# Semaphore thresholds in the hand-synchronised cross-attention plus FFN kernel: the constant-load count and the guard on reuse of the transposed activations

A Trainium2 kernel in raw Bass, reviewed for correctness before it was run.

## The reference

~~~python
import numpy as np
import jax
import jax.numpy as jnp
def _softmax(x, axis=-1):
    return jax.nn.softmax(x, axis=axis)
def _gelu(x):
    return jax.nn.gelu(x, approximate=True)
def _silu(x):
    return jax.nn.silu(x)
def _sigmoid(x):
    return jax.nn.sigmoid(x)
def _layernorm(x, axis=-1, eps=1e-05):
    m = jnp.mean(x, axis=axis, keepdims=True)
    v = jnp.var(x, axis=axis, keepdims=True)
    return (x - m) / jnp.sqrt(v + eps)
def _scatter_add(tgt, idx, src, axis=0):
    return tgt.at[idx].add(src)
def _segment_sum(src, seg, n):
    return jax.ops.segment_sum(src, seg, n)
kernel_name = 'mk_xattn_ffn_d1_seqx_r4_b64dce'
def setup_inputs(seed: int=0):
    np.random.seed(seed)
    _w = jnp.asarray
    def _rec_inputs():
        import jax
        import jax.numpy as jnp
        _rk = jax.random.key(seed)
        x = -0.0002928 + 1 * jax.random.normal(jax.random.fold_in(_rk, 1), (8, 512, 256), jnp.float32)
        _lenS = 512 - jax.random.randint(jax.random.fold_in(_rk, 7), (8,), 0, max(1, 512 // 4) + 1, jnp.int32)
        _lenS2 = 512 - jax.random.randint(jax.random.fold_in(_rk, 8), (8,), 0, max(1, 512 // 4) + 1, jnp.int32)
        _ctx_1024P = jax.random.normal(jax.random.fold_in(_rk, 11), (8, 16, 256), jnp.float32)
        _ctx_1024c = jax.random.dirichlet(jax.random.fold_in(_rk, 511), 0.3 * jnp.ones((16,), jnp.float32), (8, 512))
        _ctx_1024t = jnp.einsum('bsk,bkd->bsd', _ctx_1024c, _ctx_1024P)
        _ctx_1024t = _ctx_1024t * jax.lax.rsqrt(jnp.mean(jnp.square(_ctx_1024t)) + 1e-12) * 0.953939
        ctx_1024 = -1.39393e-06 + 0.999914 * (_ctx_1024t + 0.3 * jax.random.normal(jax.random.fold_in(_rk, 611), (8, 512, 256), jnp.float32))
        return (x, ctx_1024)
    x, ctx_1024 = _rec_inputs()
    def _L0_xattn_setup():
        import jax, jax.numpy as jnp
        import numpy as np
        import math
        NUM_HEADS = 16
        SIZE = 256
        HEAD_SIZE = SIZE // NUM_HEADS
        B, S = (2, 512)
        def _split_heads(x):
            b, s, _ = x.shape
            return x.reshape(b, s, NUM_HEADS, HEAD_SIZE).transpose(0, 2, 1, 3)
        key = jax.random.key(seed)
        ks = jax.random.split(key, 11)
        sc = 1.0 / math.sqrt(SIZE)
        inp = {'q': jax.random.normal(ks[0], (B, S, SIZE), dtype=jnp.float32), 'k': jax.random.normal(ks[1], (B, S, SIZE), dtype=jnp.float32), 'v': jax.random.normal(ks[2], (B, S, SIZE), dtype=jnp.float32), 'Wq': jax.random.normal(ks[3], (SIZE, SIZE), dtype=jnp.float32) * sc, 'bq': jax.random.normal(ks[4], (SIZE,), dtype=jnp.float32) * sc, 'Wk': jax.random.normal(ks[5], (SIZE, SIZE), dtype=jnp.float32) * sc, 'bk': jax.random.normal(ks[6], (SIZE,), dtype=jnp.float32) * sc, 'Wv': jax.random.normal(ks[7], (SIZE, SIZE), dtype=jnp.float32) * sc, 'bv': jax.random.normal(ks[8], (SIZE,), dtype=jnp.float32) * sc, 'Wo': jax.random.normal(ks[9], (SIZE, SIZE), dtype=jnp.float32) * sc, 'bo': jax.random.normal(ks[10], (SIZE,), dtype=jnp.float32) * sc}
        return inp
    _L0_xattn_all = _L0_xattn_setup()
    _L0_xattn_in = {k: v for k, v in _L0_xattn_all.items() if k in ('Wq', 'bq', 'Wk', 'bk', 'Wv', 'bv', 'Wo', 'bo')}
    del _L0_xattn_all
    def _L0_ffn_setup():
        import jax, jax.numpy as jnp
        import numpy as np
        NUM_GEMMS = 8
        HIDDEN = 256
        INTER = 1024
        key = jax.random.key(seed)
        k_x, k_w1, k_b1, k_w2, k_b2 = jax.random.split(key, 5)
        x = jax.random.normal(k_x, (8, 512, HIDDEN), dtype=jnp.float32)
        s1 = 1.0 / np.sqrt(HIDDEN)
        s2 = 1.0 / np.sqrt(INTER)
        W1 = jax.random.uniform(k_w1, (NUM_GEMMS, INTER, HIDDEN), jnp.float32, -s1, s1)
        b1 = jax.random.uniform(k_b1, (NUM_GEMMS, INTER), jnp.float32, -s1, s1)
        W2 = jax.random.uniform(k_w2, (NUM_GEMMS, HIDDEN, INTER), jnp.float32, -s2, s2)
        b2 = jax.random.uniform(k_b2, (NUM_GEMMS, HIDDEN), jnp.float32, -s2, s2)
        return {'x': x, 'W1': W1, 'b1': b1, 'W2': W2, 'b2': b2}
    _L0_ffn_all = _L0_ffn_setup()
    _L0_ffn_in = {k: v for k, v in _L0_ffn_all.items() if k in ('W1', 'b1', 'W2', 'b2')}
    del _L0_ffn_all
    return {'x': x, 'ctx_1024': ctx_1024, 'L0_xattn_Wq': _L0_xattn_in['Wq'], 'L0_xattn_bq': _L0_xattn_in['bq'], 'L0_xattn_Wk': _L0_xattn_in['Wk'], 'L0_xattn_bk': _L0_xattn_in['bk'], 'L0_xattn_Wv': _L0_xattn_in['Wv'], 'L0_xattn_bv': _L0_xattn_in['bv'], 'L0_xattn_Wo': _L0_xattn_in['Wo'], 'L0_xattn_bo': _L0_xattn_in['bo'], 'L0_ffn_W1': _L0_ffn_in['W1'], 'L0_ffn_b1': _L0_ffn_in['b1'], 'L0_ffn_W2': _L0_ffn_in['W2'], 'L0_ffn_b2': _L0_ffn_in['b2']}
def reference(x, ctx_1024, L0_xattn_Wq, L0_xattn_bq, L0_xattn_Wk, L0_xattn_bk, L0_xattn_Wv, L0_xattn_bv, L0_xattn_Wo, L0_xattn_bo, L0_ffn_W1, L0_ffn_b1, L0_ffn_W2, L0_ffn_b2):
    import jax
    import jax.numpy as jnp
    def _L0_xattn_ref(q, k, v, Wq, bq, Wk, bk, Wv, bv, Wo, bo):
        import jax, jax.numpy as jnp
        import numpy as np
        import math
        NUM_HEADS = 16
        SIZE = 256
        HEAD_SIZE = SIZE // NUM_HEADS
        B, S = (2, 512)
        def _split_heads(x):
            b, s, _ = x.shape
            return x.reshape(b, s, NUM_HEADS, HEAD_SIZE).transpose(0, 2, 1, 3)
        qh = _split_heads(q @ Wq.T + bq) / math.sqrt(HEAD_SIZE)
        kh = _split_heads(k @ Wk.T + bk)
        vh = _split_heads(v @ Wv.T + bv)
        scores = jnp.einsum('bhqd,bhkd->bhqk', qh, kh)
        attn = jax.nn.softmax(scores, axis=-1)
        ctx = jnp.einsum('bhqk,bhkd->bhqd', attn, vh)
        ctx = ctx.transpose(0, 2, 1, 3).reshape(q.shape[0], -1, SIZE)
        return ctx @ Wo.T + bo
    def _L0_ffn_ref(x, W1, b1, W2, b2):
        import jax, jax.numpy as jnp
        import numpy as np
        NUM_GEMMS = 8
        HIDDEN = 256
        INTER = 1024
        orig_shape = x.shape
        token_num = int(np.prod(orig_shape[:-1]))
        m = token_num // NUM_GEMMS
        xg = x.reshape(NUM_GEMMS, m, HIDDEN)
        h1 = jnp.einsum('gmh,goh->gmo', xg, W1) + b1[:, None, :]
        h2 = jnp.einsum('gmo,gho->gmh', h1, W2) + b2[:, None, :]
        return h2.reshape(orig_shape)
    x = x + _L0_xattn_ref(_layernorm(x, axis=-1), ctx_1024, ctx_1024, L0_xattn_Wq, L0_xattn_bq, L0_xattn_Wk, L0_xattn_bk, L0_xattn_Wv, L0_xattn_bv, L0_xattn_Wo, L0_xattn_bo)
    x = x + _L0_ffn_ref(_layernorm(x, axis=-1), L0_ffn_W1, L0_ffn_b1, L0_ffn_W2, L0_ffn_b2)
    return x
_drawn_inputs = setup_inputs
def setup_inputs(seed=0):
    import zlib
    import numpy as np
    out = dict(_drawn_inputs(seed))
    spreads = {}
    factors = {'L0_xattn_bq': 4.595, 'L0_xattn_bk': 8.0, 'L0_ffn_b1': 3.302, 'L0_ffn_b2': 3.791}
    for name, (base, spread) in spreads.items():
        noise = np.random.default_rng([zlib.crc32(name.encode()), seed]).standard_normal(out[name].shape)
        drawn = base * np.exp(spread * noise) if base else spread * noise
        out[name] = jnp.asarray(drawn.astype(out[name].dtype))
    for name, factor in factors.items():
        out[name] = (out[name] * factor).astype(out[name].dtype)
    return out
~~~

## The kernel before

This version deadlocked:

~~~text
DeadlockException: Deadlock detected!
simulate(): machine quiescent with 9 timeline(s) still parked — deadlock:
  core 0 I-2541: parked on SemWait { wait: SyncWait { sync_type: semaphore, id: 100, ant_name: Some("const_in"), wait_mode: sem_ge_imm, wait_value: Some(160), wait_reg: None }, receive_overhead_ns: 8 }
  core 0 I-2542: parked on DeviceAcquire { device: Engine { engine: Activation, component: WAIT_STAGE }, role: OTHER, parts: DeviceParts { mask: 65535, mode: 0 } }
  core 0 I-2544: parked on DeviceAcquire { device: Engine { engine: Activation, component: WAIT_STAGE }, role: OTHER, parts: DeviceParts { mask: 65535, mode: 0 } }
  core 0 I-2546: parked on DeviceAcquire { device: Engine { engine: Activation, component: WAIT_STAGE }, role: OTHER, parts: DeviceParts { mask: 65535, mode: 0 } }
  core 0 I-2549: parked on DeviceAcquire { device: Engine { engine: Activation, component: WAIT_STAGE }, role: OTHER, parts: DeviceParts { mask: 65535, mode: 0 } }
  core 0 I-3520: parked on SemWait { wait: SyncWait { sync_type: semaphore, id: 112, ant_name: Some("act_set"), wait_mode: sem_ge_imm, wait_value: Some(2), wait_reg: None }, receive_overhead_ns: 11 }
  core 0 I-445: parked on SemWait { wait: SyncWait { sync_type: semaphore, id: 112, ant_name: Some("act_set"), wait_mode: sem_ge_imm, wait_value: Some(2), wait_reg: None }, receive_overhead_ns: 12 }
[cut]
~~~

~~~python
from contextlib import ExitStack
import concourse.bass as bass
from concourse import mybir
F32 = mybir.dt.float32
F32R = mybir.dt.float32r
ALU = mybir.AluOpType
ACT = mybir.ActivationFunctionType
AX = mybir.AxisListType
P = 128
B = 8
S = 512
D = 256
H = 16
HD = D // H
INTER = 1024
C = S // P
F = D // P
OC = INTER // P
QUADS = H // 4
UNITS = QUADS * 16
LEAD = 24
EPS = 1e-5
SCALE = float(HD) ** -0.5
SLOTS = ((0, 0), (1, 0), (0, 1), (1, 1))
ZROW, MROW = 64, 96
KN, KS = MROW, MROW + 2
LAST = B - 1
def xattn_ffn(nc, x, ctxT, wqT, bq, wkT, bk, wvT, bv, woT, bo, w1, b1, w2T, b2, out):
    with ExitStack() as stack:
        def sb(name, shape, dt=F32):
            return stack.enter_context(nc.sbuf_tensor(name, shape, dt))
        def pb(name):
            return stack.enter_context(nc.psum_tensor(name, [P, S], F32))
        def sem(name):
            return stack.enter_context(nc.semaphore(name))
        ident = sb("ident", [P, P])
        ones = sb("ones", [P, P])
        half_lo = sb("half_lo", [P, 1])
        half_hi = sb("half_hi", [P, 1])
        neg_half = sb("neg_half", [P, C])
        neg_one = sb("neg_one", [P, S])
        wq_in = sb("wq_in", [P, F, D])
        wq = sb("wq", [P, F, D])
        wk = sb("wk", [P, F, D])
        wv = sb("wv", [P, F, D])
        wo = sb("wo", [P, F, D])
        bq_in = sb("bq_in", [P, 2])
        bqk = sb("bqk", [P, 2, 2])
        bv_all = sb("bv_all", [P, 2, D])
        bo_all = sb("bo_all", [P, D])
        x_in = sb("x_in", [P, C, D])
        x_bo_next = sb("x_bo_next", [P, C, D])
        x_bo = sb("x_bo", [P, C, D])
        ctx_in = sb("ctx_in", [P, F, S])
        normed = sb("normed", [P, C, D])
        normedT = sb("normedT", [P, F, S])
        stats = [sb(f"stats{i}", [P, C, 6]) for i in range(2)]
        mean_var = [sb(f"mean_var{i}", [P, C, 2]) for i in range(2)]
        var_eps = [sb(f"var_eps{i}", [P, C]) for i in range(2)]
        rstd = [sb(f"rstd{i}", [P, C]) for i in range(2)]
        hi = sb("hi", [P, 2, 2, S], F32R)
        lo = sb("lo", [P, 2, 2, S], F32R)
        qs = sb("qs", [P, H, S], F32R)
        ks = sb("ks", [P, H, S], F32R)
        v_nat = sb("v_nat", [P, C, D])
        vs = sb("vs", [P, C, H, 32])
        neg_max = sb("neg_max", [P, 2, 16])
        max_hi = sb("max_hi", [16, P], F32R)
        max_lo = sb("max_lo", [16, P], F32R)
        probs = [sb(f"probs{i}", [P, 4, S]) for i in range(2)]
        even_ctx = sb("even_ctx", [P, S])
        even_sum = sb("even_sum", [P, S])
        pair_ctx = sb("pair_ctx", [P, S])
        pair_sum = sb("pair_sum", [P, S])
        sum_here = sb("sum_here", [P, S])
        inv_sum = sb("inv_sum", [P, S])
        attnT = sb("attnT", [P, 2, S])
        y = sb("y", [P, C, D])
        y_b = sb("y_b", [P, C, D])
        res = sb("res", [P, C, D])
        w1_in = sb("w1_in", [P, OC, D])
        w2_in = sb("w2_in", [P, OC, D])
        b1_in = sb("b1_in", [P, OC])
        b2_in = sb("b2_in", [1, D])
        b2_part = sb("b2_part", [P, OC, D])
        b2_all = sb("b2_all", [P, D])
        w21 = sb("w21", [P, F, D])
        st_bank = [pb("st0"), pb("st1")]
        nat_bank = [pb("nat0"), pb("nat1")]
        pv_bank = [pb("pv0"), pb("pv1")]
        misc = [pb("misc0"), pb("misc1")]
        const_in = sem("const_in")
        x_loaded = sem("x_loaded")
        ctx_loaded = sem("ctx_loaded")
        ffn_loaded = sem("ffn_loaded")
        stacked = [sem(f"stacked{g}") for g in range(QUADS)]
        max_rows = sem("max_rows")
        stored = sem("stored")
        pool_set = sem("pool_set")
        dve_set = sem("dve_set")
        act_set = sem("act_set")
        st_done = sem("st_done")
        nat_done = sem("nat_done")
        pv_done = sem("pv_done")
        maxT_done = sem("maxT_done")
        xT_done = sem("xT_done")
        qk_done = sem("qk_done")
        v_done = sem("v_done")
        wo_done = sem("wo_done")
        b2_done = sem("b2_done")
        yT_done = sem("yT_done")
        z_done = sem("z_done")
        w21_done = sem("w21_done")
        exp_done = sem("exp_done")
        xT_ready = sem("xT_ready")
        yT_ready = sem("yT_ready")
        hi_ready = sem("hi_ready")
        even_out = sem("even_out")
        b2_ready = sem("b2_ready")
        w21_ready = sem("w21_ready")
        max_done = sem("max_done")
        lo_ready = sem("lo_ready")
        maxhi_ready = sem("maxhi_ready")
        max_ready = sem("max_ready")
        v_ready = sem("v_ready")
        odd_out = sem("odd_out")
        sum_ready = sem("sum_ready")
        y_ready = sem("y_ready")
        out_ready = sem("out_ready")
        stat_done = [sem("xstat_done"), sem("ystat_done")]
        aggr_done = [sem("xaggr_done"), sem("yaggr_done")]
        eps_done = [sem("xeps_done"), sem("yeps_done")]
        rstd_ready = [sem("xrstd_ready"), sem("yrstd_ready")]
        norm_ready = [sem("xnorm_ready"), sem("ynorm_ready")]
        v_stacked = sem("v_stacked")
        inv_ready = sem("inv_ready")
        attn_ready = sem("attn_ready")
        xbo_next_ready = sem("xbo_next_ready")
        xbo_ready = sem("xbo_ready")
        yb_ready = sem("yb_ready")
        b2_step = sem("b2_step")
        b2_part_ready = sem("b2_part_ready")
        passed = {e.engine: sem(f"passed_{n}") for e, n in
                  ((nc.sync, "sp"), (nc.vector, "dve"), (nc.gpsimd, "pool"))}
        CONSTS = 10 * 16
        def wait(eng, s, value):
            if not (isinstance(value, int) and value <= 0):
                eng.wait_ge(s, value)
        def wait_apart(eng, s, value):
            wait(eng, s, value)
            if not isinstance(value, int):
                eng.sem_inc(passed[eng.engine], 1)
        def turns(eng, turn):
            turn(0, False, True, True)
            with eng.Fori(1, B - 2) as b:
                turn(b, True, True, True)
            turn(B - 2, True, True, False)
            turn(B - 1, True, False, False)
        block = stack.enter_context(nc.Block())
        @block.sync
        def _(sp):
            def load_x(b):
                sp.dma_start(x_in[:, :, :], x[b].rearrange("(p c) d -> p c d", c=C)).then_inc(x_loaded, 16)
            def load_ctx(b):
                sp.dma_start(ctx_in[:, :, :], ctxT[b].rearrange("f p s -> p f s")).then_inc(ctx_loaded, 16)
            def load_ffn(b):
                sp.dma_start(w1_in[:, :, :], w1[b].rearrange("(p o) d -> p o d", o=OC)).then_inc(ffn_loaded, 16)
                sp.dma_start(w2_in[:, :, :], w2T[b].rearrange("(p o) d -> p o d", o=OC)).then_inc(ffn_loaded, 16)
                sp.dma_start(b1_in[:, :], b1[b].rearrange("(p o) -> p o", o=OC)).then_inc(ffn_loaded, 16)
                sp.dma_start(b2_in[:, :], b2[b].rearrange("(a d) -> a d", a=1)).then_inc(ffn_loaded, 16)
            def stack_quad(b, g):
                wait_apart(sp, lo_ready, 4 * b + 2 * (g // 2) + 2)
                wait_apart(sp, st_done, UNITS * (b - 1) + 16 * g + 16)
                rows = slice(64 * (g % 2), 64 * (g % 2) + 64)
                for s, halves in enumerate(SLOTS):
                    for which, dst in ((0, qs), (1, ks)):
                        src = (hi, lo)[halves[which]]
                        sp.dma_start(dst[16 * s:16 * s + 16, 4 * g:4 * g + 4, :].bitcast(F32),
                                     src[rows, which, g // 2, :].bitcast(F32)).then_inc(stacked[g], 16)
            def store_max(b, g):
                wait_apart(sp, max_ready, 4 * b + g + 1)
                wait_apart(sp, st_done, UNITS * (b - 1) + 16 * g + 16)
                for r, src in enumerate((max_hi, max_lo)):
                    dst = qs[MROW + r:MROW + r + 1, 4 * g:4 * g + 4, :].bitcast(F32)
                    sp.dma_start(dst.rearrange("a h (c t) -> a (h c) t", c=C),
                                 src[:, :].bitcast(F32)).then_inc(max_rows, 16)
            def store_out(b, half):
                wait_apart(sp, out_ready, 2 * b + half + 1)
                sp.dma_start(out[b].rearrange("(p c) d -> p c d", c=C)[:, 2 * half:2 * half + 2, :],
                             res[:, 2 * half:2 * half + 2, :]).then_inc(stored, 16)
            def turn(b, post, prep, load):
                if post:
                    stack_quad(b, 3)
                    wait_apart(sp, w21_done, b)
                    wait_apart(sp, b2_part_ready, b)
                    load_ffn(b)
                store_max(b, 1)
                if prep:
                    stack_quad(b + 1, 0)
                store_max(b, 2)
                if prep:
                    stack_quad(b + 1, 1)
                if load:
                    wait_apart(sp, norm_ready[0], 4 * (b + 2))
                    wait_apart(sp, xbo_next_ready, b + 2)
                    load_x(b + 2)
                    wait_apart(sp, v_done, 2 * (b + 2))
                    wait_apart(sp, qk_done, 4 * (b + 2))
                    load_ctx(b + 2)
                if post:
                    store_out(b - 1, 0)
                    store_out(b - 1, 1)
                store_max(b, 3)
                if prep:
                    stack_quad(b + 1, 2)
                    store_max(b + 1, 0)
            load_x(0)
            sp.dma_start(wq_in[:, :, :], wqT.rearrange("(f p) d -> p f d", p=P)).then_inc(const_in, 16)
            sp.dma_start(bq_in[:, :], bq).then_inc(const_in, 16)
            load_ctx(0)
            sp.dma_start(wk[:, :, :], wkT.rearrange("(f p) d -> p f d", p=P)).then_inc(const_in, 16)
            sp.dma_start(bqk[:, 1, :], bk).then_inc(const_in, 16)
            sp.dma_start(wv[:, :, :], wvT.rearrange("(f p) d -> p f d", p=P)).then_inc(const_in, 16)
            for i in range(2):
                sp.dma_start(bv_all[:, i, :], bv.partition_broadcast(P)).then_inc(const_in, 16)
            sp.dma_start(bo_all[:, :], bo.partition_broadcast(P)).then_inc(const_in, 16)
            sp.dma_start(wo[:, :, :], woT.rearrange("(f p) d -> p f d", p=P)).then_inc(const_in, 16)
            load_ffn(0)
            sp.wait_ge(dve_set, 8)
            for g in range(QUADS):
                stack_quad(0, g)
                if g == 0:
                    sp.wait_ge(norm_ready[0], 4)
                    sp.wait_ge(xbo_next_ready, 1)
                    load_x(1)
                    sp.wait_ge(v_done, 2)
                    sp.wait_ge(qk_done, 4)
                    load_ctx(1)
            store_max(0, 0)
            turns(sp, turn)
            store_out(LAST, 0)
            store_out(LAST, 1)
            sp.wait_ge(stored, 32 * B)
        @block.tensor
        def _(pe):
            mm = nc.tensor.matmul
            def nat(b, n):
                g, j, c = n // 16, n % 16 // 4, n % 4
                h = 4 * g + j
                if n % 16 == 0:
                    wait(pe, stacked[g], 128 * (b + 1))
                wait(pe, max_done, UNITS * b + n - 1)
                mm(nat_bank[n % 2][:, :], qs[0:KN, h, c * P:(c + 1) * P], ks[0:KN, h, :],
                   start=True, stop=True).then_inc(nat_done, 1)
            def st(b, u):
                g, kc, j = u // 16, u % 16 // 4, u % 4
                h = 4 * g + j
                if u % 16 == 0:
                    wait(pe, max_rows, 32 * (4 * b + g + 1))
                wait(pe, exp_done, UNITS * b + u - 1)
                mm(st_bank[u % 2][:, :], ks[0:KS, h, kc * P:(kc + 1) * P], qs[0:KS, h, :],
                   start=True, stop=True).then_inc(st_done, 1)
            def pv(b, n):
                g, kc = n // 4, n % 4
                if kc == 0:
                    wait(pe, v_stacked, 4 * b + g + 1)
                    if g % 2 == 0:
                        wait(pe, even_out, 2 * (2 * b + g // 2))
                    else:
                        wait(pe, odd_out, 2 * (2 * b + g // 2))
                wait(pe, exp_done, UNITS * b + 4 * n + 4)
                for j in range(4):
                    last = mm(pv_bank[g % 2][32 * j:32 * j + 32, :], vs[:, kc, 4 * g + j, :],
                              probs[n % 2][:, j, :], start=(kc == 0), stop=(kc == 3),
                              tile_position=(0, 32 * j), skip_group_check=True)
                last.then_inc(pv_done, 1)
            def transposeT(bank, f, done):
                for c in range(C):
                    last = nc.tensor.transpose(misc[bank][:, c * P:(c + 1) * P],
                                               normed[:, c, f * P:(f + 1) * P], ident[:, :])
                last.then_inc(done, 1)
            def xT(b, f, bank):
                wait(pe, norm_ready[0], 4 * b + 4)
                transposeT(bank, f, xT_done)
            def yT(b, f, bank):
                wait(pe, norm_ready[1], 4 * b + 4)
                transposeT(bank, f, yT_done)
            def maxT(b, g, bank):
                wait(pe, max_done, UNITS * b + 16 * g + 16)
                nc.tensor.transpose(misc[bank][0:16, 0:P], neg_max[:, g % 2, :],
                                    ident[:, :]).then_inc(maxT_done, 1)
            def qk(b, i, bank, f):
                which, m = i % 2, i // 2
                if which == 0:
                    wait(pe, xT_ready, 2 * b + 2)
                src, w = (normedT, wq) if which == 0 else (ctx_in, wk)
                last = mm(misc[bank][:, :], w[:, f, m * P:(m + 1) * P], src[:, f, :],
                          start=(f == 0), stop=(f == F - 1))
                if f == F - 1:
                    last.then_inc(qk_done, 1)
            def v(b, c, bank):
                if c == 0:
                    wait(pe, ctx_loaded, 16 * (b + 1))
                for f in range(F):
                    last = mm(misc[bank][:, (c % 2) * D:(c % 2 + 1) * D], ctx_in[:, f, c * P:(c + 1) * P],
                              wv[:, f, :], start=(f == 0), stop=(f == F - 1))
                if c % 2:
                    last.then_inc(v_done, 1)
            def wo_(b, c, bank):
                if c == 0:
                    wait(pe, attn_ready, 2 * b + 2)
                for f in range(F):
                    last = mm(misc[bank][:, (c % 2) * D:(c % 2 + 1) * D], attnT[:, f, c * P:(c + 1) * P],
                              wo[:, f, :], start=(f == 0), stop=(f == F - 1))
                if c % 2:
                    last.then_inc(wo_done, 1)
            def b2sum(b, bank):
                wait(pe, b2_part_ready, b + 1)
                mm(misc[bank][:, 0:D], ones[:, :], b2_part[:, 0, :], start=True, stop=True).then_inc(b2_done, 1)
            def z(b, c, bank):
                if c == 0:
                    wait(pe, yT_ready, 2 * b + 2)
                    wait(pe, w21_ready, b + 1)
                for f in range(F):
                    last = mm(misc[bank][:, (c % 2) * D:(c % 2 + 1) * D], normedT[:, f, c * P:(c + 1) * P],
                              w21[:, f, :], start=(f == 0), stop=(f == F - 1))
                if c % 2:
                    last.then_inc(z_done, 1)
            def w21_part(b, n, bank):
                f, o = n // OC, n % OC
                if n == 0:
                    wait(pe, ffn_loaded, 64 * (b + 1))
                last = mm(misc[bank][:, f * D:(f + 1) * D], w1_in[:, o, f * P:(f + 1) * P], w2_in[:, o, :],
                          start=(o == 0), stop=(o == OC - 1))
                if n == F * OC - 1:
                    last.then_inc(w21_done, 1)
            def jobs(b, u, post, prep):
                if prep:
                    if u == 6:
                        wait(pe, w21_ready, b)
                        wait(pe, v_ready, 2 * b + 2)
                    if u in (6, 7):
                        v(b + 1, u - 6, 0)
                    if u == 8:
                        wait(pe, max_ready, 4 * b + 1)
                    if u in (8, 9):
                        v(b + 1, u - 6, 1)
                if u == 10:
                    wait(pe, v_ready, 2 * b + 3 if prep else 0)
                    wait(pe, w21_ready, b)
                    maxT(b, 1, 0)
                if prep:
                    if u == 11:
                        wait(pe, v_ready, 2 * b + 4)
                        xT(b + 1, 0, 1)
                    if u == 12:
                        wait(pe, max_ready, 4 * b + 2)
                        xT(b + 1, 1, 0)
                if post:
                    if u == 14:
                        wait(pe, xT_ready, 2 * b + 3 if prep else 0)
                        wait(pe, max_ready, 4 * b + 1)
                    if u in (14, 15):
                        wo_(b - 1, u - 14, 1)
                    if u == 16:
                        wait(pe, xT_ready, 2 * b + 4 if prep else 0)
                        wait(pe, max_ready, 4 * b + 2)
                    if u in (16, 17):
                        wo_(b - 1, u - 14, 0)
                if prep:
                    if u == 18:
                        wait(pe, y_ready, 2 * b - 1 if post else 0)
                    if u in (18, 19):
                        qk(b + 1, 0, 1, u - 18)
                    if u == 20:
                        wait(pe, y_ready, 2 * b if post else 0)
                    if u in (20, 21):
                        qk(b + 1, 1, 0, u - 20)
                    if u == 22:
                        wait(pe, lo_ready, 4 * b + 5)
                    if u in (22, 23):
                        qk(b + 1, 2, 1, u - 22)
                    if u == 24:
                        wait(pe, lo_ready, 4 * b + 6)
                    if u in (24, 25):
                        qk(b + 1, 3, 0, u - 24)
                if u == 26:
                    wait(pe, lo_ready, 4 * b + 7 if prep else 0)
                    wait(pe, y_ready, 2 * b - 1 if post else 0)
                    maxT(b, 2, 1)
                if post:
                    if u == 28:
                        wait(pe, lo_ready, 4 * b + 8 if prep else 0)
                        wait(pe, y_ready, 2 * b)
                        b2sum(b - 1, 0)
                    if u == 30:
                        wait(pe, max_ready, 4 * b + 3)
                        yT(b - 1, 0, 1)
                    if u == 31:
                        wait(pe, b2_ready, b)
                        yT(b - 1, 1, 0)
                    if u in (33, 34):
                        z(b - 1, u - 33, 1)
                    if u in (35, 36):
                        z(b - 1, u - 33, 0)
                if u == 42:
                    wait(pe, out_ready, 2 * b - 1 if post else 0)
                    wait(pe, max_ready, 4 * b + 3)
                    maxT(b, 3, 1)
                if u == 43:
                    wait(pe, out_ready, 2 * b if post else 0)
                    wait(pe, lo_ready, 4 * b + 8 if prep else 0)
                if 43 <= u < 59:
                    w21_part(b, u - 43, 0)
                if u == 59 and prep:
                    wait(pe, max_ready, 4 * b + 4)
                    maxT(b + 1, 0, 1)
            def turn(b, post, prep, load):
                for u in range(UNITS):
                    st(b, u)
                    n = u + LEAD
                    if n < UNITS:
                        nat(b, n)
                    elif prep:
                        nat(b + 1, n - UNITS)
                    if u % 4 == 2:
                        if u > 4:
                            pv(b, u // 4 - 1)
                        elif post:
                            pv(b - 1, 15)
                    jobs(b, u, post, prep)
            pe.wait_ge(pool_set, 4)
            pe.wait_ge(dve_set, 8)
            pe.wait_ge(act_set, 2)
            xT(0, 0, 1)
            xT(0, 1, 0)
            pe.wait_ge(const_in, CONSTS)
            pe.wait_ge(ctx_loaded, 16)
            for i, bank in enumerate((1, 0, 1, 0)):
                if i >= 2:
                    pe.wait_ge(lo_ready, i - 1)
                for f in range(F):
                    qk(0, i, bank, f)
            for c in range(C):
                if c % 2 == 0:
                    pe.wait_ge(lo_ready, 4 if c == 0 else 3)
                v(0, c, c // 2)
            for n in range(LEAD):
                nat(0, n)
                if n == 18:
                    pe.wait_ge(v_ready, 2)
                    maxT(0, 0, 1)
            turns(pe, turn)
            pv(LAST, 15)
            pe.wait_ge(max_ready, 4 * B)
            wo_(LAST, 0, 1)
            wo_(LAST, 1, 1)
            pe.wait_ge(w21_ready, B)
            wo_(LAST, 2, 0)
            wo_(LAST, 3, 0)
            pe.wait_ge(y_ready, 2 * B)
            b2sum(LAST, 0)
            yT(LAST, 0, 1)
            pe.wait_ge(b2_ready, B)
            yT(LAST, 1, 0)
            for c in range(C):
                z(LAST, c, 1 - c // 2)
        @block.scalar
        def _(act):
            def exp(b, u):
                kc, j = u // 4, u % 4
                wait(act, st_done, UNITS * b + u + 1)
                if j == 0:
                    wait(act, pv_done, 16 * b + kc - 1)
                act.activation(probs[kc % 2][:, j, :], st_bank[u % 2][:, :], ACT.Exp).then_inc(exp_done, 1)
            def xT_copy(b, f, bank):
                wait(act, xT_done, 2 * b + f + 1)
                wait(act, z_done, 2 * (b - 2) + 2)
                wait(act, qk_done, 4 * (b - 1) + 3)
                act.activation(normedT[:, f, :], misc[bank][:, :], ACT.Copy).then_inc(xT_ready, 1)
            def yT_copy(b, f, bank, prep):
                wait(act, yT_done, 2 * b + f + 1)
                wait(act, qk_done, 4 * (b + 2) + 3 if prep else 0)
                wait(act, z_done, 2 * b)
                act.activation(normedT[:, f, :], misc[bank][:, :], ACT.Copy).then_inc(yT_ready, 1)
            def hi_half(b, i, bank):
                which, m = i % 2, i // 2
                wait(act, qk_done, 4 * b + i + 1)
                for g in (2 * m, 2 * m + 1):
                    wait(act, stacked[g], 128 * b)
                act.activation(hi[:, which, m, :], misc[bank][:, :], ACT.Identity,
                               bias=bqk[:, which, m:m + 1]).then_inc(hi_ready, 1)
            def even_quad(b, pair):
                n = 2 * b + pair
                wait(act, pv_done, 16 * b + 8 * pair + 4)
                wait(act, odd_out, 2 * n)
                act.activation(even_ctx[:, :], pv_bank[0][:, :], ACT.Copy,
                               scale=half_lo[:, 0:1]).then_inc(even_out, 1)
                act.activation(even_sum[:, :], pv_bank[0][:, :], ACT.Copy,
                               scale=half_hi[:, 0:1]).then_inc(even_out, 1)
            def b2_copy(b):
                wait(act, b2_done, b + 1)
                wait(act, yb_ready, b)
                act.activation(b2_all[:, :], misc[0][:, 0:D], ACT.Copy).then_inc(b2_ready, 1)
            def w21_copy(b):
                wait(act, w21_done, b + 1)
                wait(act, z_done, 2 * b)
                act.activation(w21[:, :, :], misc[0][:, :].rearrange("p (f d) -> p f d", f=F),
                               ACT.Copy).then_inc(w21_ready, 1)
            def turn(b, post, prep, load):
                for u in range(UNITS):
                    exp(b, u)
                    if prep:
                        if u == 12:
                            xT_copy(b + 1, 0, 1)
                        if u == 13:
                            xT_copy(b + 1, 1, 0)
                        if u in (20, 22, 24, 26):
                            i = (u - 20) // 2
                            hi_half(b + 1, i, 1 - i % 2)
                    if u in (20, 52):
                        even_quad(b, u // 32)
                    if post:
                        if u == 29:
                            b2_copy(b - 1)
                        if u in (31, 32):
                            f = u - 31
                            yT_copy(b - 1, f, 1 - f, prep)
                    if u == 60:
                        w21_copy(b)
            act.wait_ge(const_in, CONSTS)
            act.activation(wq[:, :, :], wq_in[:, :, :], ACT.Copy, scale=SCALE).then_inc(act_set, 1)
            act.activation(bqk[:, 0, :], bq_in[:, :], ACT.Copy, scale=SCALE).then_inc(act_set, 1)
            xT_copy(0, 0, 1)
            xT_copy(0, 1, 0)
            act.wait_ge(act_set, 2)
            act.wait_ge(dve_set, 8)
            for i in range(4):
                hi_half(0, i, 1 - i % 2)
            turns(act, turn)
            b2_copy(LAST)
            yT_copy(LAST, 0, 1, False)
            yT_copy(LAST, 1, 0, False)
        @block.vector
        def _(dve):
            def row_max(b, n):
                g = n // 16
                wait(dve, nat_done, UNITS * b + n + 1)
                if n % 16 == 0:
                    wait(dve, maxT_done, 4 * b + g - 1)
                dve.tensor_reduce(neg_max[:, g % 2, n % 16:n % 16 + 1], nat_bank[n % 2][:, :], AX.X, ALU.max,
                                  negate=True).then_inc(max_done, 1)
            def max_halves(b, g, bank):
                wait(dve, maxT_done, 4 * b + g + 1)
                wait(dve, max_rows, 32 * (4 * b + g))
                dve.tensor_copy(max_hi[:, :], misc[bank][0:16, 0:P]).then_inc(maxhi_ready, 1)
                wait(dve, maxhi_ready, 4 * b + g + 1)
                dve.tensor_tensor(max_lo[:, :], misc[bank][0:16, 0:P], max_hi[:, :].bitcast(F32),
                                  ALU.subtract).then_inc(max_ready, 1)
            def statistics(which, b, src, c0, c1):
                wait(dve, aggr_done[which], 4 * b)
                for c in range(c0, c1):
                    dve.bn_stats(stats[which][:, c, :], src[:, c, :]).then_inc(stat_done[which], 1)
            def aggregate(which, b):
                wait(dve, stat_done[which], 4 * b + 4)
                wait_apart(dve, norm_ready[which], 4 * b)
                for c in range(C):
                    dve.bn_aggr(mean_var[which][:, c, :], stats[which][:, c, :]).then_inc(aggr_done[which], 1)
            def normalise(which, b, src, c0, c1):
                wait(dve, rstd_ready[which], b + 1)
                for c in range(c0, c1):
                    dve.tensor_scalar(normed[:, c, :], src[:, c, :], mean_var[which][:, c, 0:1],
                                      rstd[which][:, c:c + 1], ALU.subtract,
                                      ALU.mult).then_inc(norm_ready[which], 1)
            def lo_half(b, i, bank):
                which, m = i % 2, i // 2
                wait(dve, hi_ready, 4 * b + i + 1)
                dve.scalar_tensor_tensor(lo[:, which, m, :], misc[bank][:, :], bqk[:, which, m:m + 1],
                                         hi[:, which, m, :].bitcast(F32), ALU.add,
                                         ALU.subtract).then_inc(lo_ready, 1)
            def v_copy(b, half, bank):
                wait(dve, v_done, 2 * b + half + 1)
                wait(dve, v_stacked, 4 * b)
                dve.tensor_tensor(v_nat[:, 2 * half:2 * half + 2, :],
                                  misc[bank][:, :].rearrange("p (c d) -> p c d", c=2), bv_all[:, :, :],
                                  ALU.add).then_inc(v_ready, 1)
            def odd_quad(b, pair):
                n = 2 * b + pair
                wait(dve, pv_done, 16 * b + 8 * pair + 8)
                wait(dve, even_out, 2 * n + 2)
                wait(dve, attn_ready, n)
                dve.scalar_tensor_tensor(pair_ctx[:, :], pv_bank[1][:, :], half_hi[:, 0:1], even_ctx[:, :],
                                         ALU.mult, ALU.add).then_inc(odd_out, 1)
                dve.scalar_tensor_tensor(pair_sum[:, :], pv_bank[1][:, :], half_lo[:, 0:1], even_sum[:, :],
                                         ALU.mult, ALU.add).then_inc(odd_out, 1)
                wait_apart(dve, odd_out, 2 * n + 2)
                dve.stream_shuffle(sum_here[:, :], pair_sum[:, :],
                                   [(i + 16) % 32 for i in range(32)]).then_inc(sum_ready, 1)
            def y_half(b, half, bank):
                wait(dve, wo_done, 2 * b + half + 1)
                wait(dve, xbo_ready, b + 1)
                wait(dve, yb_ready, b)
                wait(dve, norm_ready[1], 4 * b)
                dve.tensor_tensor(y[:, 2 * half:2 * half + 2, :],
                                  misc[bank][:, :].rearrange("p (c d) -> p c d", c=2),
                                  x_bo[:, 2 * half:2 * half + 2, :], ALU.add).then_inc(y_ready, 1)
                wait(dve, y_ready, 2 * b + half + 1)
                statistics(1, b, y, 2 * half, 2 * half + 2)
            def out_half(b, half, bank):
                wait(dve, z_done, 2 * b + half + 1)
                wait(dve, yb_ready, b + 1)
                wait(dve, stored, 32 * b)
                dve.tensor_tensor(res[:, 2 * half:2 * half + 2, :],
                                  misc[bank][:, :].rearrange("p (c d) -> p c d", c=2),
                                  y_b[:, 2 * half:2 * half + 2, :], ALU.add).then_inc(out_ready, 1)
            def turn(b, post, prep, load):
                for u in range(UNITS):
                    n = u + LEAD
                    if n < UNITS:
                        row_max(b, n)
                    elif prep:
                        row_max(b + 1, n - UNITS)
                    if prep:
                        if u in (0, 1):
                            if u == 0:
                                wait(dve, x_loaded, 16 * (b + 2))
                            statistics(0, b + 1, x_in, 2 * u, 2 * u + 2)
                        if u == 2:
                            aggregate(0, b + 1)
                    if post and u == 4:
                        odd_quad(b - 1, 1)
                    if prep:
                        if u == 7:
                            wait(dve, xT_done, 2 * (b + 1))
                            wait(dve, yT_done, 2 * (b - 1) if post else 0)
                        if u in (7, 8):
                            normalise(0, b + 1, x_in, 2 * (u - 7), 2 * (u - 7) + 2)
                        if u in (9, 10):
                            v_copy(b + 1, u - 9, u - 9)
                    if u == 11:
                        max_halves(b, 1, 0)
                    if post:
                        if u in (16, 18):
                            half = (u - 16) // 2
                            y_half(b - 1, half, 1 - half)
                        if u == 19:
                            aggregate(1, b - 1)
                    if prep and u in (20, 22, 24, 26):
                        i = (u - 20) // 2
                        lo_half(b + 1, i, 1 - i % 2)
                    if post:
                        if u == 25:
                            wait(dve, xT_done, 2 * (b + 2) if prep else 0)
                            wait(dve, yT_done, 2 * (b - 1))
                        if u in (25, 26):
                            normalise(1, b - 1, y, 2 * (u - 25), 2 * (u - 25) + 2)
                    if u == 27:
                        max_halves(b, 2, 1)
                    if post and u in (35, 37):
                        half = (u - 35) // 2
                        out_half(b - 1, half, 1 - half)
                    if u == 36:
                        odd_quad(b, 0)
                    if u == 43:
                        max_halves(b, 3, 1)
                    if u == 60 and prep:
                        max_halves(b + 1, 0, 1)
            dve.memset(ones[:, :], 1.0).then_inc(dve_set, 1)
            dve.wait_ge(pool_set, 4)
            halves = ident[:, :].rearrange("p (j h d) -> p h j d", j=4, h=2)
            dve.tensor_reduce(half_lo[:, :], halves[:, 0], AX.XY, ALU.add).then_inc(dve_set, 1)
            dve.tensor_reduce(half_hi[:, :], halves[:, 1], AX.XY, ALU.add).then_inc(dve_set, 1)
            dve.wait_ge(x_loaded, 16)
            statistics(0, 0, x_in, 0, 4)
            aggregate(0, 0)
            normalise(0, 0, x_in, 0, 4)
            dve.memset(qs[ZROW:MROW, :, :].bitcast(F32), 0.0).then_inc(dve_set, 1)
            dve.memset(ks[ZROW:MROW, :, :].bitcast(F32), 0.0).then_inc(dve_set, 1)
            dve.memset(ks[MROW:KS, :, :].bitcast(F32), 1.0).then_inc(dve_set, 1)
            dve.memset(vs[:, :, :, :], 1.0).then_inc(dve_set, 1)
            dve.memset(b2_all[:, :], 0.0).then_inc(dve_set, 1)
            dve.wait_ge(act_set, 2)
            dve.wait_ge(const_in, CONSTS)
            for i in range(4):
                lo_half(0, i, 1 - i % 2)
            v_copy(0, 0, 0)
            v_copy(0, 1, 1)
            for n in range(LEAD):
                row_max(0, n)
                if n == 19:
                    max_halves(0, 0, 1)
            turns(dve, turn)
            odd_quad(LAST, 1)
            y_half(LAST, 0, 1)
            y_half(LAST, 1, 0)
            aggregate(1, LAST)
            dve.wait_ge(yT_done, 2 * LAST)
            normalise(1, LAST, y, 0, 4)
            out_half(LAST, 0, 1)
            out_half(LAST, 1, 0)
        @block.gpsimd
        def _(pool):
            def inverse_root(which, b):
                wait(pool, aggr_done[which], 4 * b + 4)
                wait_apart(pool, norm_ready[which], 4 * b)
                pool.tensor_scalar(var_eps[which][:, :], mean_var[which][:, :, 1], EPS, None,
                                   ALU.add).then_inc(eps_done[which], 1)
                wait(pool, eps_done[which], b + 1)
                pool.tensor_tensor(rstd[which][:, :], var_eps[which][:, :], neg_half[:, :],
                                   ALU.pow).then_inc(rstd_ready[which], 1)
            def v_stack(b, g):
                wait(pool, v_ready, 2 * b + 2)
                wait_apart(pool, pv_done, 16 * (b - 1) + 4 * g + 4)
                at = 16 * (g % 2)
                pool.tensor_copy(vs[:, :, 4 * g:4 * g + 4, at:at + 16],
                                 v_nat[:, :, 64 * g:64 * g + 64].rearrange("p c (h d) -> p c h d", h=4))\
                    .then_inc(v_stacked, 1)
            def divide(b, pair):
                n = 2 * b + pair
                wait(pool, sum_ready, n + 1)
                wait(pool, attn_ready, n)
                pool.tensor_tensor(inv_sum[:, :], sum_here[:, :], neg_one[:, :], ALU.pow).then_inc(inv_ready, 1)
                wait(pool, inv_ready, n + 1)
                wait(pool, wo_done, 2 * b)
                pool.tensor_tensor(attnT[:, pair, :], pair_ctx[:, :], inv_sum[:, :],
                                   ALU.mult).then_inc(attn_ready, 1)
            def keep_next(b):
                wait(pool, x_loaded, 16 * (b + 1))
                wait(pool, xbo_ready, b)
                for c in range(C):
                    last = pool.tensor_tensor(x_bo_next[:, c, :], x_in[:, c, :], bo_all[:, :], ALU.add)
                last.then_inc(xbo_next_ready, 1)
            def keep(b):
                wait(pool, xbo_next_ready, b + 1)
                wait_apart(pool, y_ready, 2 * b)
                pool.tensor_copy(x_bo[:, :, :], x_bo_next[:, :, :]).then_inc(xbo_ready, 1)
            def add_b2(b):
                wait(pool, y_ready, 2 * b + 2)
                wait(pool, b2_ready, b + 1)
                wait(pool, out_ready, 2 * b)
                for c in range(C):
                    last = pool.tensor_tensor(y_b[:, c, :], y[:, c, :], b2_all[:, :], ALU.add)
                last.then_inc(yb_ready, 1)
            def b2_parts(b):
                wait(pool, ffn_loaded, 64 * (b + 1))
                wait(pool, b2_done, b)
                pool.tensor_tensor(b2_part[:, :, :], w2_in[:, :, :], b1_in[:, :].unsqueeze(2).to_broadcast([P, OC, D]),
                                   ALU.mult).then_inc(b2_step, 1)
                for k, width in enumerate((4, 2, 1)):
                    wait(pool, b2_step, 4 * b + k + 1)
                    pool.tensor_tensor(b2_part[:, 0:width, :], b2_part[:, 0:width, :],
                                       b2_part[:, width:2 * width, :], ALU.add).then_inc(b2_step, 1)
                wait(pool, b2_step, 4 * b + 4)
                pool.tensor_tensor(b2_part[0:1, 0, :], b2_part[0:1, 0, :], b2_in[:, :],
                                   ALU.add).then_inc(b2_part_ready, 1)
            def turn(b, post, prep, load):
                if prep:
                    inverse_root(0, b + 1)
                if post:
                    v_stack(b, 3)
                    divide(b - 1, 1)
                    inverse_root(1, b - 1)
                keep(b)
                if prep:
                    keep_next(b + 1)
                    v_stack(b + 1, 0)
                if post:
                    add_b2(b - 1)
                if prep:
                    v_stack(b + 1, 1)
                divide(b, 0)
                b2_parts(b)
                if prep:
                    v_stack(b + 1, 2)
            pool.memset(ident[:, :], 0.0).then_inc(pool_set, 1)
            pool.memset(neg_half[:, :], -0.5).then_inc(pool_set, 1)
            pool.memset(neg_one[:, :], -1.0).then_inc(pool_set, 1)
            pool.wait_ge(pool_set, 1)
            pool.affine_select(out=ident[:, :], in_=ident[:, :], compare_op=ALU.not_equal, fill=1.0, base=0,
                               pattern=[[-1, P]], channel_multiplier=1).then_inc(pool_set, 1)
            pool.wait_ge(pool_set, 4)
            inverse_root(0, 0)
            pool.wait_ge(const_in, CONSTS)
            pool.wait_ge(dve_set, 8)
            keep_next(0)
            for g in range(QUADS):
                v_stack(0, g)
            turns(pool, turn)
            divide(LAST, 1)
            inverse_root(1, LAST)
            add_b2(LAST)
def kernel(**inputs):
    import numpy as np
    import concourse.bacc as bacc
    from concourse.bass_utils import run_bass_kernel_spmd
    a = {k: np.asarray(v) for k, v in inputs.items()}
    def by_quad(w):
        return w.reshape((2, 2, 4, HD) + w.shape[1:]).swapaxes(2, 3).reshape(w.shape)
    wo_rows = a["L0_xattn_Wo"].T.reshape(2, 2, 4, HD, D).transpose(0, 2, 1, 3, 4).reshape(D, D)
    arrays = {
        "x": a["x"],
        "ctxT": a["ctx_1024"].transpose(0, 2, 1).reshape(B, F, P, S),
        "wqT": by_quad(a["L0_xattn_Wq"]).T,
        "bq": by_quad(a["L0_xattn_bq"]).reshape(2, P).T,
        "wkT": by_quad(a["L0_xattn_Wk"]).T,
        "bk": by_quad(a["L0_xattn_bk"]).reshape(2, P).T,
        "wvT": a["L0_xattn_Wv"].T,
        "bv": a["L0_xattn_bv"],
        "woT": wo_rows,
        "bo": a["L0_xattn_bo"],
        "w1": a["L0_ffn_W1"],
        "b1": a["L0_ffn_b1"],
        "w2T": a["L0_ffn_W2"].transpose(0, 2, 1),
        "b2": a["L0_ffn_b2"],
    }
    nc = bacc.Bacc("TRN2", target_bir_lowering=False, num_devices=1)
    arrays = {k: np.ascontiguousarray(v) for k, v in arrays.items()}
    args = [nc.dram_tensor(k, v.shape, mybir.dt.from_np(v.dtype), kind="ExternalInput").ap()
            for k, v in arrays.items()]
    args.append(nc.dram_tensor("out", (B, S, D), F32, kind="ExternalOutput").ap())
    xattn_ffn(nc, *args)
    r = run_bass_kernel_spmd(nc, [arrays], core_ids=[0])
    return r.results[0]["out"]
~~~

## The change

The kernel runs layernorm, 16-head cross-attention and a fused linear FFN for eight batches on raw engines, with every ordering done by counting semaphores and a software pipeline of 64 units per batch. This revision makes `CONSTS` equal to the number of constant loads that SP issues. It also makes `xT_copy` wait for the FFN product that last read `normedT`, the one finished in the previous turn. Everything else, including the hi/lo split of the scores and the banks shared by side jobs, is kept.

~~~diff
--- before.py
+++ after.py
@@ -141,9 +141,9 @@
         b2_step = sem("b2_step")
         b2_part_ready = sem("b2_part_ready")
         passed = {e.engine: sem(f"passed_{n}") for e, n in
                   ((nc.sync, "sp"), (nc.vector, "dve"), (nc.gpsimd, "pool"))}
-        CONSTS = 10 * 16
+        CONSTS = 9 * 16
         def wait(eng, s, value):
             if not (isinstance(value, int) and value <= 0):
                 eng.wait_ge(s, value)
         def wait_apart(eng, s, value):
@@ -474,9 +474,9 @@
                     wait(act, pv_done, 16 * b + kc - 1)
                 act.activation(probs[kc % 2][:, j, :], st_bank[u % 2][:, :], ACT.Exp).then_inc(exp_done, 1)
             def xT_copy(b, f, bank):
                 wait(act, xT_done, 2 * b + f + 1)
-                wait(act, z_done, 2 * (b - 2) + 2)
+                wait(act, z_done, 2 * (b - 2))
                 wait(act, qk_done, 4 * (b - 1) + 3)
                 act.activation(normedT[:, f, :], misc[bank][:, :], ACT.Copy).then_inc(xT_ready, 1)
             def yT_copy(b, f, bank, prep):
                 wait(act, yT_done, 2 * b + f + 1)
~~~

## The check

The check is the build for the chip, then a run in the instruction-level simulator with its race detector on. The run must end, and the outputs must be finite and agree with the reference within bounds. The ways it can end:

A. it passes
B. a data race: two accesses to the same memory (SBUF, PSUM or DRAM) that nothing orders, a PSUM bank conflict among them
C. a semaphore race: a wait that different increments can meet, or an increment or clear that is not ordered with a wait and can change what the wait sees
D. deadlock or hang: instructions wait on each other for ever, whether the build finds the cycle, the simulator stops, or the run times out
E. NaN or inf turns up in an output or on the way
F. wrong values: finite, but they differ from the reference by more than the check allows
G. a read of memory that was never written or still holds another tile's data, or an access out of bounds
H. the build refuses the kernel: no space, an operand or instruction that the hardware rules do not allow, or a check of the builder such as low-precision accumulation
I. the chip stops the program with an error

## The review, before the run

**Changed thresholds.** The `const_in` DMAs are wq_in, bq_in, wk, bqk, wv, bv twice, bo_all and wo. That is nine, so 144 can be reached and means all have landed.

In turn b, `xT_copy(b + 1)` runs at u=12 and `z(b - 1)` only at u=33. The old threshold, 2b, needed that later product. The new value is 2(b+1-2) = 2(b-1), which is reached when `z(b-2)` finished in turn b-1. That is the last FFN reader of `normedT`. The other reader, qk with i=0 and i=2, is covered by `4 * (b - 1) + 3`. In the loop the smallest value is 0 (b=1), never negative. `yT_copy` waits for the qk of batch b+1 and for the earlier z.

**misc banks, in PE order.**
- Bank 0: v 0/1, maxT 1, xT f1, wo 2/3, qk1, qk3, b2sum, yT f1, z 2/3, w21.
- Bank 1: v 2/3, maxT 1→none, xT f0, wo 0/1, qk0, qk2, maxT 2, yT f0, z 0/1, maxT 3, next maxT 0.
- Each step waits for the previous reader: `v_ready` 2b+3 and 2b+4, `max_ready` 4b+1 to 4b+4, `xT_ready`, `y_ready`, `lo_ready` 4b+5 to 4b+8, `b2_ready`, `yT_ready`, `out_ready`, `w21_ready`.
- The first turn, the last turn and the tail agree. ACT and DVE do not read one bank together, because `lo_half` waits `hi_ready`.

**Other PSUM.**
- st, nat: the wait of u-1 or n-1 frees the bank used two units earlier.
- pv: `even_out` and `odd_out` at 2(2b+g//2) cover both reads. The four column tiles sit in separate quadrants, so each `start` clears only its own bits (the PSUM page).
- Groups in one quadrant of a bank close before the next opens.

**SBUF reuse.**
- qs/ks: `stack_quad` and `store_max` wait for the previous batch's st of that quad.
- hi/lo: `hi_half` waits `stacked[g]` at 128b for both quads, and lo follows through `hi_ready`.
- normed: alternating `xT_done` and `yT_done` guards match.
- x_in, ctx_in and FFN loads wait for their last consumers.
- vs, v_nat, pair_ctx, attnT, y, y_b, res, b2_part and max_hi/lo each have a matching wait.
- Same-engine read-after-write has a wait or a chain. DVE's read of `half_hi`, for example, is ordered through ACT's `dve_set` wait and `even_out`.

**Deadlock, traced by unit.** The setup counts are DVE 8, Pool 4 and ACT 2.
- DVE u=2 aggregate → Pool rstd → DVE u=7 normalise → PE u=11 xT → ACT u=12 → PE u=14.
- PE u=2 pv(b-1,15) → DVE u=4 → Pool divide → PE u=14 wo → DVE u=16/18 → PE u=18/20.
- SP: `stack_quad(b+1,0)` needs lo at u=22, before `store_max(b,2)` at u=27, which st needs at u=32. `store_out` needs u=37, before `store_max(b,3)` at u=43, needed at u=48.
- FFN: PE u=31 needs ACT u=29, z at u=33 needs ACT u=32, and out_half needs Pool's add_b2, which needs nothing later.
- Turn 7 and the tail close, and `stored` reaches 256.

**Semaphore meetings.** Each engine semaphore has one incrementing engine. DMA semaphores are waited on only at full group totals (128, 64, 32, 16). A later group is issued only after the earlier wait is known to have passed.

**Layout and numerics.** `by_quad` gives rows d*4+j, matching the 64-row to 16×4 DMA. The Wo row permutation matches 32j+16·parity+d. Tokens use 4p+c on load and store. Matmuls read rows 0–95 or 0–97, all written. The four hi/lo products keep near-fp32 scores, and the maximum is subtracted before Exp. W1ᵀW2ᵀ fusion is valid because the FFN has no activation.

**Least trusted.** The main loop has never run, since the old version stopped at setup. Pool's strided `vs` writes beside PE reads of other quads, and groups that signal only on `last`, rely on exact byte ranges and in-order completion in the detector. The previous version reached simulation, so the builder accepts the same instructions.

A 0.70, B 0.08, C 0.05, D 0.06, E 0.01, F 0.05, G 0.02, H 0.02, I 0.01

Forecast: A.

## The result

The version passed the check.

## Why

**The constant count.** SP issues nine transfers on `const_in`: wq_in, bq_in, wk, bqk, wv, bv twice (`for i in range(2)`), bo_all and wo. Nine times 16 is 144, which is the new `CONSTS`.

The earlier run decides this point. It stopped with an instruction parked on `const_in` at 160, a value no further transfer could supply. ACT stands first with `act.wait_ge(const_in, CONSTS)`, and only afterwards increments `act_set`. The printed waits for `act_set` at 2 follow from that. A smaller value such as 128 could be met while one constant was still in flight (not run).

**The guard on `normedT`.** In ACT's turn, `xT_copy(b + 1, ...)` stands at u=12 and 13 and `yT_copy(b - 1, ...)` at u=31 and 32. In PE's turn, `z(b - 1, ...)` stands at u=33 to 36.
- The old threshold for batch b+1 came to 2b, so it asked for `z(b-1)` of the same turn.
- That product waits for `wait(pe, yT_ready, 2 * b + 2)` called with b-1, which ACT raises only at u=32.
- ACT at u=12 would therefore have waited on its own later work. Turn 0 has no z, so `z_done` would still be 0 against a threshold of 2 in turn 1.

This second cycle was not run, because the setup stop came first. The earlier message therefore does not show it; the code does.

The new value is 2(b-1). It is 0 in turn 1 and 2 in turn 2, which `z(0)` has supplied in turn 1. It covers `z(b-2)`, the last FFN product to read `normedT`. The other readers are qk with i=0 and i=2 of batch b. `wait(act, qk_done, 4 * (b - 1) + 3)`, called with b+1, asks for 4b+3, the third of that batch's four counts.

**Writing `normedT` the second time.** `yT_copy(b - 1)` asks for `qk_done` at 4(b+1)+3, so the qk of batch b+1 has read the x version. PE does that at u=18 to 23, and ACT asks at u=31. Had the batch offset been one too large, qk of a batch not yet started would be needed and the turn would stop (not run).

**misc bank 0.** `w21_part` fills it at u=43 to 58 and ACT reads it at u=60. The next PE writer is v in the following turn, behind `wait(pe, w21_ready, b)` at u=6. When there is no prep, the same wait at u=10 guards `maxT(b, 1, 0)`. Without it, the order would rest on PE's `exp_done` waits in `st`, which ACT meets with work it issues after that read (not run).

**`normed`.** DVE writes it from u=7 after `xT_done` 2(b+1) and `yT_done` 2(b-1), and again from u=25 after `xT_done` 2(b+2). Each pair of transposes has then read the previous contents.

**Score rows.** `max_halves` waits for `max_rows` at 32(4b+g). The previous pair of stores has then landed before `max_hi` and `max_lo` change and before the next pair is issued.

**What the evidence does not settle.** Both thresholds changed together, and only the pair was run. By the PSUM page, matmuls complete in issue order, so `xT_done` already follows `z(b-2)` on PE. Whether the check would pass with the `z_done` wait removed altogether is not shown. The passing run gives no error figures, so the margin in the values is unknown.

## On a chip

No chip run is shown. The PSUM page says that accesses by two engines to one bank and quadrant at the same time raise an error and can leave wrong data, and the DMA page says that only a full completion count means the data has landed. By the code, the waits examined here respect both, but real timing and the accuracy of the float32r products and the Exp table are left open.

## The review in hindsight

The forecast was right. The deciding step was the substitution: "The new value is 2(b+1-2) = 2(b-1), which is reached when `z(b-2)` finished in turn b-1." With the two sentences before it, it set the threshold against both the last reader and the place of the waiter in the turn. Counting the nine DMAs closed the other change.

The review also saw that the main loop had never run, and it traced the deadlock by unit instead of stopping at the reported wait.

There are small flaws. The bank 1 list contains the unclear entry "maxT 1→none"; `maxT(b, 1, 0)` uses bank 0, and the bank 0 list has it right. The line on DMA totals names 128, 64, 32 and 16 and leaves out the 144 of `const_in`. The old cycle is hinted at with "needed that later product"; its return path stands apart, in the deadlock trace, as "z at u=33 needs ACT u=32", and the two are not joined.

## What to carry to other kernels

When a hand-written threshold changes, count the increments that can have been issued by then, and place the producer against the waiter's own later instructions. A deadlock report shows where that run stopped: here a setup wait stood in front of a second cycle that only the code shows. For a set of DMAs sharing one semaphore, wait for the full total, since by the DMA page a partial count does not say which bytes have landed, and check that no later DMA on that semaphore can be issued before these have landed, since its early increments can fill the count.
